# Gated cross-attention and routed squared-ReLU feed-forward block over eight sequences

A Trainium2 kernel in raw Bass, and a series of changes to it. Each change is traced through the code, then its result is given.

The kernel processes eight sequences as four pairs: layer norm, cross-attention with a gated residual, then a squared-ReLU feed-forward part with a routed path and a second gated residual into `xall`. Sync issues the DMAs, PE the matmuls and transposes, scalar and vector empty the PSUM banks and split operands into high and low parts, and gpsimd prepares `ident`, the inverse deviations and `xg`. Two shared PSUM banks are handed round as numbered fills: `g_full` counts fills written by PE and `g_done` counts fills consumed. Everything else is ordered by explicit semaphores, nine of which start at 2 through vector's `credit` memsets. The last loop updates `xall` pair by pair, and sync stores each pair once `out_ready` has counted its two updates.

## The inputs

The reference program's inputs, by name, type and shape:

~~~text
x: float32 [8, 128, 512]
ctx_4096: float32 [8, 128, 512]
g_xattn: float32 [1]
g_ffn: float32 [1]
L0_xattn_Wq: float32 [512, 512]
L0_xattn_Wk: float32 [512, 128]
L0_xattn_Wv: float32 [512, 128]
L0_xattn_Wo: float32 [512, 512]
L0_ffn_gate_w: float32 [512, 8]
L0_ffn_up_w: float32 [512, 1024]
L0_ffn_down_w: float32 [1024, 512]
L0_ffn_fc1_w: float32 [512, 256]
L0_ffn_fc2_w: float32 [256, 512]
L0_ffn_expert_w: float32 [256, 256]
L0_ffn_ln_gamma: float32 [512]
L0_ffn_ln_beta: float32 [512]
~~~

## The kernel

This version passes the check below. Parts that the changes do not touch are left out, as marked.

~~~python
from contextlib import ExitStack
import concourse.bass as bass
from concourse import mybir
FP32 = mybir.dt.float32
FP32R = mybir.dt.float32r
ALU = mybir.AluOpType
ACT = mybir.ActivationFunctionType
AX = mybir.AxisListType
P = 128
NSEQ = 8
SEQ = 128
D = 512
KT = D // P
HEADS, KV, HD = 32, 8, 16
GROUP = HEADS // KV
NPAIR = HEADS // 2
PAIRS = NSEQ // 2
T = 2 * SEQ
KVD = KV * HD
INT, LAT, NE = 1024, 256, 8
MT = INT // P
LT = LAT // P
STACK = 3 * 2 * HD
MAXROWS = 4
OWN2 = 7
SCALE = float(HD) ** -0.5
EPS = 1e-5
class Fill:
    def __init__(self, number, loop=0):
        self.bank, self.before, self.loop = number % 2, number // 2, loop
    def full(self):
        return self.before + 1 + self.loop
    def earlier(self):
        return self.before + self.loop
FIRST = ["xT0", "xT1", "cT0", "cT1", "q0", "q1", "k", "K0", "K1", "K2", "K3", "V", "mT0"]
BODY = ["xT0", "xT1", "mT1", "cT0", "cT1", "q0", "q1", "k", "K0", "K1", "K2", "K3", "V", "o0", "mT0", "o1"]
LAST = ["mT1", "eT", "ef0", "ef1", "o0", "o1"]
SPLIT = ["xT0", "xT1", "cT0", "cT1", "q0", "q1", "k"]
WEIGH_AFTER = {5: 0, 8: 1, 12: 2}
def fill_first(name):
    return Fill(FIRST.index(name))
def fill_body(name, i):
    return Fill(len(FIRST) + BODY.index(name), i * (len(BODY) // 2))
def fill_last(name):
    return Fill(len(FIRST) + len(BODY) * (PAIRS - 1) + LAST.index(name))
def flamingo_block(nc, x, ctx, g_attn, g_ffn, Wq, Wk, Wv, Wo, gate_w, up_w, down_w, fc1_w, fc2_w,
                   expert_w, gamma, beta, out):
    stack = ExitStack()
    with stack:
        def sb(name, shape, dt=FP32):
            return stack.enter_context(nc.sbuf_tensor(name, shape, dt))
        def sem(name):
            return stack.enter_context(nc.semaphore(name))
        store = sb("store", [P, 28736], FP32R)
        taken = [0]
        def part(cols, at=None):
            at = taken[0] if at is None else at
            taken[0] = max(taken[0], at + cols)
            return at
        def view(at, *dims):
            n = 1
            for d in dims:
                n *= d
            v = store[:, at:at + n]
            names = "abcde"[:len(dims)]
            if len(dims) > 1:
                v = v.rearrange(f"p ({' '.join(names)}) -> p {' '.join(names)}",
                                **{names[j]: dims[j] for j in range(1, len(dims))})
            return v
# ... lines 70 to 102 left out
        raw = sb("raw", [P, 5120])
        raw2 = sb("raw2", [P, 1568])
        expT = sb("expT", [P, LT, LAT])
        over = probs[:, :, :, :, :].rearrange("p u j e t -> p (u j e t)").rearrange("p (n b d) -> p n b d", n=4, b=2)
        relu, hfull, ysum = over[:, 0], over[:, 1], over[:, 2]
        scaled = over[:, 3]
        xg = sb("xg", [P, 2, D])
        gammab = sb("gammab", [P, D])
        betab = sb("betab", [P, D])
        top8 = sb("top8", [P, 2, 8])
        rw = sb("rw", [P, 2])
        mv2 = sb("mv2", [P, 2, 2])
        credit = sb("credit", [P, 18])
        st2 = sb("st2", [P, 2, 6])
        vare2 = sb("vare2", [P, 2])
        rstd2 = sb("rstd2", [P, 2])
        nbias2 = sb("nbias2", [P, 2])
        mx = sb("mx", [P, 2, NPAIR, 2])
        negmax = sb("negmax", [P, 2, MAXROWS, NPAIR])
        maxT = sb("maxT", [MAXROWS * NPAIR, 2, P], FP32R)
        ident = sb("ident", [P, P])
        parity = sb("parity", [P, 2])
        maxsel = sb("maxsel", [P, 2])
        stats = sb("stats", [P, NSEQ, 6])
        mv = sb("mv", [P, NSEQ, 2])
# ... lines 128 to 133 left out
        def bank(name):
            return stack.enter_context(nc.psum_tensor(name, [P, 512], FP32))
# ... lines 136 to 161 left out
        up_hi, up_lo, down_hi, down_lo = sem("up_hi"), sem("up_lo"), sem("down_hi"), sem("down_lo")
        small_lo = sem("small_lo")
        affine_ready = sem("affine_ready")
        x2n_ready, x2_full, x2_hi, x2_lo = sem("x2n_ready"), sem("x2_full"), sem("x2_hi"), sem("x2_lo")
        up_full, up_free, h_full, h_hi, h_lo = sem("up_full"), sem("up_free"), sem("h_full"), sem("h_hi"), sem("h_lo")
        lat_full, lat_hi, lat_lo, logits_full, rw_ready = (
            sem("lat_full"), sem("lat_hi"), sem("lat_lo"), sem("logits_full"), sem("rw_ready"))
        down_full, y_ready, routed_full, routed_scaled = (
            sem("down_full"), sem("y_ready"), sem("routed_full"), sem("routed_scaled"))
        var2_ready, rstd2_ready, xg_ready, out_ready = (
            sem("var2_ready"), sem("rstd2_ready"), sem("xg_ready"), sem("out_ready"))
        own2 = sem("own2")
        own = sem("own")
        def raw_view(t, at, n):
            return t[:, at:at + KT * n].rearrange("p (k n) -> p k n", k=KT)
        def wait_apart(eng, signal, value):
            eng.wait_ge(ident_ready, 1)
            eng.wait_ge(signal, value)
        block = stack.enter_context(nc.Block())
        @block.sync
        def _(sp):
            x_v = x.rearrange("s t d -> t s d")
            sp.dma_start(xall[:, 0:2, :], x_v[:, 0:2, :]).then_inc(x0_in, 16)
            sp.dma_start(raw[:, 0:2048].rearrange("p (k n) -> p k n", k=KT),
                         Wq.rearrange("(k p) n -> p k n", p=P)).then_inc(wq_in, 16)
            sp.dma_start(ctxb[:, :, :], ctx[0:2].rearrange("s t d -> t s d")).then_inc(ctx_in, 16)
            sp.dma_start(raw[:, 2048:2560].rearrange("p (k n) -> p k n", k=KT),
                         Wk.rearrange("(k p) n -> p k n", p=P)).then_inc(wkv_in, 16)
            sp.dma_start(raw[:, 2560:3072].rearrange("p (k n) -> p k n", k=KT),
                         Wv.rearrange("(k p) n -> p k n", p=P)).then_inc(wkv_in, 16)
            sp.dma_start(xall[:, 2:NSEQ, :], x_v[:, 2:NSEQ, :]).then_inc(xrest_in, 16)
            wo_v = Wo.rearrange("(hh j pp r) n -> hh pp j r n", hh=2, j=4, pp=2)
            for hh in range(2):
                for pp in range(2):
                    kt = 2 * hh + pp
                    sp.dma_start(raw[:, 3072 + kt * D:3072 + (kt + 1) * D], wo_v[hh, pp]).then_inc(wo_in, 16)
            sp.dma_start(gates[:, 0:1], g_attn.rearrange("(a b) -> a b", a=1).to_broadcast([P, 1])).then_inc(gates_in, 16)
            sp.dma_start(gates[:, 1:2], g_ffn.rearrange("(a b) -> a b", a=1).to_broadcast([P, 1])).then_inc(gates_in, 16)
            def load_ctx(i, F):
                f = F("cT1")
                sp.wait_ge(g_full[f.bank], f.full())
                sp.dma_start(ctxb[:, :, :], ctx[bass.ds(2 * i, 2)].rearrange("s t d -> t s d")).then_inc(ctx_in, 16)
            def stack_q(b, F, st_done):
                for name in ("q0", "q1"):
                    f = F(name)
                    sp.wait_ge(g_done[f.bank], f.full())
                if st_done is not None:
                    sp.wait_ge(st_full, st_done)
                for term, src in enumerate((0, 0, 1)):
                    for strip in range(4):
                        sp.dma_start(
                            qs[32 * term:32 * term + 32, b, strip:NPAIR:4, :].bitcast(FP32),
                            qT[32 * strip:32 * strip + 32, src, :, b * SEQ:(b + 1) * SEQ].bitcast(FP32),
                        ).then_inc(q_stacked[b], 16)
            def stack_max(b, F):
                f = F(f"mT{b}")
                sp.wait_ge(g_done[f.bank], f.full())
                for r in range(MAXROWS):
                    sp.dma_start(qs[STACK + r:STACK + r + 1, b, :, :].bitcast(FP32),
                                 maxT[r * NPAIR:(r + 1) * NPAIR, b, :].bitcast(FP32)).then_inc(max_stacked[b], 16)
            load_ctx(1, fill_first)
            stack_q(0, fill_first, None)
            stack_q(1, fill_first, None)
            stack_max(0, fill_first)
            sp.wait_ge(wq_lo, 1)
            sp.wait_ge(wkv_lo, 2)
            sp.wait_ge(wo_lo, 1)
            sp.dma_start(raw[:, 0:KT * INT].rearrange("p (k n) -> p k n", k=KT),
                         up_w.rearrange("(k p) n -> p k n", p=P)).then_inc(up_in, 16)
# ... lines 231 to 240 left out
            def body(i, more):
                def F(name):
                    return fill_body(name, i)
                stack_max(1, F)
                stack_q(0, F, 16 * i + 8)
                if more: load_ctx(i + 2, F)
                stack_q(1, F, 16 * i + 16)
                stack_max(0, F)
            with sp.Fori(0, PAIRS - 2) as i:
                body(i, True)
            body(PAIRS - 2, False)
            stack_max(1, fill_last)
            sp.wait_ge(up_hi, 5)
            sp.wait_ge(up_lo, 5)
            sp.dma_start(raw[:, 0:MT * D].rearrange("p (k n) -> p k n", k=MT),
                         down_w.rearrange("(k p) n -> p k n", p=P)).then_inc(down_in, 16)
            with sp.Fori(0, PAIRS) as i:
                sp.wait_ge(out_ready, 2 * i + 2 + 2)
                sp.dma_start(out[bass.ds(2 * i, 2)].rearrange("s t d -> t s d"),
                             xall[:, bass.ds(2 * i, 2), :]).then_inc(stored, 16)
            sp.wait_ge(stored, 16 * PAIRS)
        @block.gpsimd
        def _(pool):
            nc.gpsimd.memset(ident[:, :], 0.0).then_inc(ident_zero, 1)
            pool.wait_ge(ident_zero, 1)
            nc.gpsimd.affine_select(out=ident[:, :], in_=ident[:, :], compare_op=ALU.not_equal, fill=1.0,
                                    base=0, pattern=[[-1, P]], channel_multiplier=1).then_inc(ident_ready, 1)
            nc.gpsimd.memset(mhalf[:, :], -0.5).then_inc(pool_const, 1)
            nc.gpsimd.memset(onepad[:, :], 0.0).then_inc(pool_const, 1)
            pool.wait_ge(pool_const, 2)
            nc.gpsimd.memset(onepad[:, HD:2 * HD], 1.0).then_inc(pool_const, 1)
            nc.gpsimd.memset(vpad[:, :, :, :], 0.0).then_inc(pool_const, 1)
            pool.wait_ge(var_ready, 1)
            nc.gpsimd.tensor_tensor(rstd[:, 0:2], vare[:, 0:2], mhalf[:, 0:2], ALU.pow).then_inc(rstd_ready, 1)
            pool.wait_ge(var_ready, 2)
            nc.gpsimd.tensor_tensor(rstd[:, 2:NSEQ], vare[:, 2:NSEQ], mhalf[:, 2:NSEQ], ALU.pow).then_inc(rstd_ready, 1)
            pool.wait_ge(wo_in, 64)
            pool.wait_ge(wo_hi, 1)
            nc.gpsimd.tensor_tensor(wo[:, 1], raw_view(raw, 3072, D), wo[:, 0].bitcast(FP32),
                                    ALU.subtract).then_inc(wo_lo, 1)
            pool.wait_ge(affine_in, 32)
            pool.wait_ge(tanh_ready, 1)
            for t in (gammab, betab):
                nc.gpsimd.tensor_scalar(t[:, :], t[:, :], tgates[:, 1:2], None, ALU.mult).then_inc(affine_ready, 1)
            def inverse_std(value):
                pool.wait_ge(var2_ready, value)
                nc.gpsimd.tensor_tensor(rstd2[:, :], vare2[:, :], mhalf[:, 0:2], ALU.pow).then_inc(rstd2_ready, 1)
            def body(i, more):
                pool.wait_ge(affine_ready, 2)
                for b in range(2):
                    pool.wait_ge(out_ready, 2 * i + b + 1)
                    nc.gpsimd.tensor_tensor(xg[:, b:b + 1, :], xall[:, bass.ds(2 * i + b, 1), :],
                                            betab[:, :].unsqueeze(1), ALU.add).then_inc(xg_ready, 1)
                if more:
                    inverse_std(2 * i + 2)
                inverse_std(2 * i + (3 if more else 2))
            inverse_std(1)
            for k in range(MT // 2, MT):
                pool.wait_ge(down_hi, k + 1)
                nc.gpsimd.tensor_tensor(down[:, 1, k, :], raw[:, k * D:(k + 1) * D], down[:, 0, k, :].bitcast(FP32),
                                        ALU.subtract).then_inc(down_lo, 1)
            f = fill_last("o1")
            pool.wait_ge(g_done[f.bank], f.full())
            with pool.Fori(0, PAIRS - 1) as i:
                body(i, True)
            body(PAIRS - 1, False)
        @block.scalar
        def _(act):
            act.wait_ge(wq_in, 16)
            nc.scalar.activation(wq[:, 0], raw_view(raw, 0, D), ACT.Copy).then_inc(wq_hi, 1)
            act.wait_ge(wkv_in, 32)
            nc.scalar.activation(wk[:, 0], raw_view(raw, 2048, KVD), ACT.Copy).then_inc(wkv_hi, 1)
            nc.scalar.activation(wv[:, 0], raw_view(raw, 2560, KVD), ACT.Copy).then_inc(wkv_hi, 1)
            def take_hi(name, F, dst, src_cols=512):
                f = F(name)
                act.wait_ge(g_full[f.bank], f.full())
                nc.scalar.activation(dst, g_bank[f.bank][:, 0:src_cols] if len(dst.shape) == 2 else
                                     g_bank[f.bank][:, 0:src_cols].rearrange("p (k t) -> p k t", k=dst.shape[1]),
                                     ACT.Copy).then_inc(g_hi, 1)
            def hi_of(name, F):
                if name[:2] in ("xT", "cT"):
                    b = int(name[2])
                    take_hi(name, F, (xT if name[0] == "x" else cT)[:, 0, :, b * SEQ:(b + 1) * SEQ])
                elif name[0] == "q":
                    m = 2 * int(name[1])
                    take_hi(name, F, qT[:, 0, m:m + 2, :])
                elif name == "k":
                    take_hi(name, F, kT[:, 0, :], T)
            def spread_k(n, F):
                f = F(f"K{n}")
                act.wait_ge(g_full[f.bank], f.full())
                for par in range(2):
                    last = nc.scalar.activation(
                        ks[0:STACK, :, 2 * n:2 * n + 2, par, :],
                        g_bank[f.bank][0:STACK, :].rearrange("p (h s t) -> p s h t", h=2, s=2),
                        ACT.Copy, scale=parity[0:STACK, par:par + 1])
                last.then_inc(g_done[f.bank], 1)
            def take_v(F):
                f = F("V")
                act.wait_ge(g_full[f.bank], f.full())
                nc.scalar.activation(vpad[:, :, :, HD:2 * HD],
                                     g_bank[f.bank][:, 0:T].rearrange("p (s h d) -> p s h d", s=2, h=KV),
                                     ACT.Copy).then_inc(g_done[f.bank], 1)
            def take_max(b, F):
                f = F(f"mT{b}")
                act.wait_ge(g_full[f.bank], f.full())
                nc.scalar.activation(maxT[:, b, :], g_bank[f.bank][0:MAXROWS * NPAIR, 0:P],
                                     ACT.Copy).then_inc(g_done[f.bank], 1)
            def exp_step(i, t):
                act.wait_ge(st_full, 16 * i + t + 1)
                g = t // 4
                if t % 4 == 0:
                    act.wait_ge(weighed, 4 * i + g + 1)
                nc.scalar.activation(probs[:, g % 2, t % 4, :, :],
                                     st_bank[t % 2][:, :].rearrange("p (a b) -> p a b", a=2),
                                     ACT.Exp, scale=SCALE).then_inc(st_free, 1)
# ... lines 357 to 369 left out
                def F(name):
                    return fill_body(name, i)
# ... lines 372 to 388 left out
            for t in range(16):
# ... lines 390 to 405 left out
                if t == 9:
                    f = fill_last("eT")
                    act.wait_ge(g_full[f.bank], f.full())
                    nc.scalar.activation(expT[:, :, :], g_bank[f.bank][:, :].rearrange("p (k n) -> p k n", k=LT),
                                         ACT.Copy).then_inc(g_done[f.bank], 1)
                if t in (11, 12):
                    f = fill_last(f"ef{t - 11}")
                    act.wait_ge(g_full[f.bank], f.full())
                    nc.scalar.activation(ef[:, 0, t - 11, :], g_bank[f.bank][:, :], ACT.Copy).then_inc(g_hi, 1)
            def x2_hi_part(i, b):
                act.wait_ge(x2_full, 2 * i + b + 1)
                nc.scalar.activation(x2T[:, 0, :, b * SEQ:(b + 1) * SEQ],
                                     st_bank[b][:, :].rearrange("p (k t) -> p k t", k=KT), ACT.Copy).then_inc(x2_hi, 1)
            for b in range(2):
                x2_hi_part(0, b)
            act.wait_ge(down_in, 16)
            act.wait_ge(st_full, 16 * PAIRS)
            for k in range(MT):
                nc.scalar.activation(down[:, 0, k, :], raw[:, k * D:(k + 1) * D], ACT.Copy).then_inc(down_hi, 1)
            def ffn(i, more):
                for u in range(MT // 2):
                    act.wait_ge(up_full, 4 * i + u + 1)
                    nc.scalar.activation(relu[:, u % 2, :], s_bank[u % 2][:, :], ACT.Relu).then_inc(up_free, 1)
                    act.wait_ge(up_free, 4 * i + u + 1 + 2)
                    act.wait_ge(h_lo, 4 * i + u + 1)
                    nc.scalar.activation(hfull[:, u % 2, :], relu[:, u % 2, :], ACT.Square).then_inc(h_full, 1)
                act.wait_ge(lat_full, i + 1)
# ... lines 433 to 437 left out
                for b in range(2):
                    act.wait_ge(routed_full, 2 * i + b + 1)
                    act.wait_ge(rw_ready, i + 1)
                    act.wait_ge(y_ready, 2 * i + b + 1)
                    nc.scalar.activation(scaled[:, b, :], o_bank[b][:, :], ACT.Copy,
                                         scale=rw[:, b:b + 1]).then_inc(routed_scaled, 1)
            with act.Fori(0, PAIRS - 1) as i:
                ffn(i, True)
            ffn(PAIRS - 1, False)
        @block.vector
        def _(dve):
            count = [0]
            def mine(ins):
                count[0] += 1
                ins.then_inc(own, 1)
                dve.wait_ge(own, count[0])
            nc.vector.memset(store[:, a_sel:a_sel + 2 * KV * STACK].bitcast(FP32), 0.0).then_inc(own, 1)
            count[0] += 1
            for n, free in enumerate((s_free, st_free, o_free, weighed, up_free, h_lo, y_ready, routed_scaled, out_ready)):
                for m in range(2):
                    nc.vector.memset(credit[:, 2 * n + m:2 * n + m + 1], 0.0).then_inc(free, 1)
            def ln_stats(lo, hi, which):
                for s in range(lo, hi):
                    last = nc.vector.bn_stats(stats[:, s, :], xall[:, s, :])
                mine(last)
                for s in range(lo, hi):
                    last = nc.vector.bn_aggr(mv[:, s, :], stats[:, s, :])
                mine(last)
                nc.vector.tensor_scalar(vare[:, lo:hi], mv[:, lo:hi, 1], EPS, None, ALU.add).then_inc(var_ready, 1)
                dve.wait_ge(rstd_ready, which)
                mine(nc.vector.scalar_tensor_tensor(out=nbias[:, lo:hi], in0=mv[:, lo:hi, 0], scalar=-1.0,
                                                    in1=rstd[:, lo:hi], op0=ALU.mult, op1=ALU.mult))
            def normalize(i):
                for b in range(2):
                    nc.vector.tensor_scalar(xn[:, b:b + 1, :], xall[:, bass.ds(2 * i + b, 1), :],
                                            rstd_col(rstd, i, b), rstd_col(nbias, i, b),
                                            ALU.mult, ALU.add).then_inc(xn_ready, 1)
            def rstd_col(t, i, b):
                return t[:, bass.ds(2 * i + b, 1)]
            def take_lo(name, F, a):
# ... lines 478 to 488 left out
                else:
                    dst, hi, src = kT[:, 1, :], kT[:, 0, :], g_bank[f.bank][:, 0:T]
                nc.vector.tensor_tensor(dst, src, hi.bitcast(FP32), ALU.subtract).then_inc(g_done[f.bank], 1)
            def spread_k(n, F):
                f = F(f"K{n}")
                dve.wait_ge(g_full[f.bank], f.full())
                for par in range(2):
                    last = nc.vector.tensor_scalar(
                        ks[0:STACK, :, 2 * n:2 * n + 2, par, :],
                        g_bank[f.bank][0:STACK, :].rearrange("p (h s t) -> p s h t", h=2, s=2),
                        parity[0:STACK, par:par + 1], None, ALU.mult)
                last.then_inc(g_done[f.bank], 1)
            def row_max(i, s):
                dve.wait_ge(s_full, 16 * i + s + 1)
                b, h = s // 8, s % 8
                nc.vector.reduce_max(mx[:, b, 2 * h:2 * h + 2, :],
                                     s_bank[s % 2][:, :].rearrange("p (a e k) -> p a e k", a=2, e=2),
                                     AX.X).then_inc(s_free, 1)
            def split_max(i, b):
                dve.wait_ge(s_free, 16 * i + 8 * b + 8 + 2)
                v = negmax[:, b].rearrange("p (e l) n -> p e l n", e=2)
                m = mx[:, b].rearrange("p n e -> p e n")
                nc.vector.tensor_scalar(v[:, :, 0, :].bitcast(FP32R), m, -1.0, None, ALU.mult).then_inc(max_split, 1)
                dve.wait_ge(max_split, 4 * i + 2 * b + 1)
                nc.vector.scalar_tensor_tensor(out=v[:, :, 1, :].bitcast(FP32R), in0=m, scalar=-1.0,
                                               in1=v[:, :, 0, :], op0=ALU.mult, op1=ALU.subtract).then_inc(max_split, 1)
# ... lines 515 to 528 left out
            def add_attention(i, b, F):
                f = F(f"o{b}")
                dve.wait_ge(g_full[f.bank], f.full())
                xb = xall[:, bass.ds(2 * i + b, 1), :].rearrange("p a d -> p (a d)")
                nc.vector.scalar_tensor_tensor(out=xb, in0=g_bank[f.bank][:, :], scalar=tgates[:, 0:1], in1=xb,
                                               op0=ALU.mult, op1=ALU.add).then_inc(g_done[f.bank], 1)
# ... lines 535 to 559 left out
            dve.wait_ge(wkv_hi, 2)
            nc.vector.tensor_tensor(wk[:, 1], raw_view(raw, 2048, KVD), wk[:, 0].bitcast(FP32), ALU.subtract).then_inc(wkv_lo, 1)
            nc.vector.tensor_tensor(wv[:, 1], raw_view(raw, 2560, KVD), wv[:, 0].bitcast(FP32), ALU.subtract).then_inc(wkv_lo, 1)
            for name in SPLIT:
                take_lo(name, fill_first, 0)
# ... lines 565 to 574 left out
                def F(name):
                    return fill_body(name, i)
# ... lines 577 to 588 left out
                head_outputs(i, 3)
                spread_k(3, F)
                for s in range(16):
                    row_max(i + 1, s)
                    if s == 3: add_attention(i, 0, F)
                    if s == 7: split_max(i + 1, 0)
                    if s == 11: add_attention(i, 1, F)
                split_max(i + 1, 1)
            seen = [0]
            def chained(ins, i):
                seen[0] += 1
                ins.then_inc(own2, 1)
                wait_apart(dve, own2, OWN2 * i + seen[0])
            def inverse_std(src, i, which):
                for b in range(2):
                    last = nc.vector.bn_stats(st2[:, b, :], src(b))
                chained(last, i)
                for b in range(2):
                    last = nc.vector.bn_aggr(mv2[:, b, :], st2[:, b, :])
                chained(last, i)
                nc.vector.tensor_scalar(vare2[:, :], mv2[:, :, 1], EPS, None, ALU.add).then_inc(var2_ready, 1)
                dve.wait_ge(rstd2_ready, which)
            def normalize2(i, which, a):
                inverse_std(lambda b: xall[:, bass.ds(2 * a + b, 1), :].rearrange("p a d -> p (a d)"), i, which)
                chained(nc.vector.scalar_tensor_tensor(out=nbias2[:, :], in0=mv2[:, :, 0], scalar=-1.0,
                                                       in1=rstd2[:, :], op0=ALU.mult, op1=ALU.mult), i)
                for b in range(2):
                    nc.vector.tensor_scalar(xn[:, b:b + 1, :], xall[:, bass.ds(2 * a + b, 1), :],
                                            rstd2[:, b:b + 1], nbias2[:, b:b + 1],
                                            ALU.mult, ALU.add).then_inc(x2n_ready, 1)
            def x2_lo_part(i, b):
                dve.wait_ge(x2_hi, 2 * i + b + 1)
                nc.vector.tensor_tensor(x2T[:, 1, :, b * SEQ:(b + 1) * SEQ],
                                        st_bank[b][:, :].rearrange("p (k t) -> p k t", k=KT),
                                        x2T[:, 0, :, b * SEQ:(b + 1) * SEQ].bitcast(FP32),
                                        ALU.subtract).then_inc(x2_lo, 1)
            normalize2(0, 1, 0)
            head_outputs(PAIRS - 1, 0)
            for k in range(KT):
                dve.wait_ge(up_hi, k + 1)
                nc.vector.tensor_tensor(up[:, 1, k, :], raw[:, k * INT:(k + 1) * INT],
                                        up[:, 0, k, :].bitcast(FP32), ALU.subtract).then_inc(up_lo, 1)
                if k == 1: head_outputs(PAIRS - 1, 1)
            dve.wait_ge(up_hi, 5)
            nc.vector.tensor_tensor(fc1[:, 1], raw_view(raw, KT * INT, LAT), fc1[:, 0].bitcast(FP32),
                                    ALU.subtract).then_inc(up_lo, 1)
            nc.vector.tensor_tensor(gw[:, 1], raw_view(raw2, 1536, NE), gw[:, 0].bitcast(FP32),
                                    ALU.subtract).then_inc(small_lo, 1)
            head_outputs(PAIRS - 1, 2)
            for l in range(LT):
                f = fill_last(f"ef{l}")
                dve.wait_ge(g_hi, len(SPLIT) * PAIRS + l + 1)
                nc.vector.tensor_tensor(ef[:, 1, l, :], g_bank[f.bank][:, :], ef[:, 0, l, :].bitcast(FP32),
                                        ALU.subtract).then_inc(g_done[f.bank], 1)
            head_outputs(PAIRS - 1, 3)
            for b in range(2):
# ... lines 645 to 647 left out
            for k in range(MT // 2):
                dve.wait_ge(down_hi, k + 1)
                nc.vector.tensor_tensor(down[:, 1, k, :], raw[:, k * D:(k + 1) * D], down[:, 0, k, :].bitcast(FP32),
                                        ALU.subtract).then_inc(down_lo, 1)
            start2 = seen[0]
            def ffn(i, more):
                seen[0] = start2
                if more:
                    normalize2(i, 2 * i + 2, i + 1)
                for u in range(MT // 2):
                    dve.wait_ge(h_full, 4 * i + u + 1)
                    src = hfull[:, u % 2, :].rearrange("p (m t) -> p m t", m=2)
                    nc.vector.tensor_copy(hT[:, 0, 2 * u:2 * u + 2, :], src).then_inc(h_hi, 1)
                    dve.wait_ge(h_hi, 4 * i + u + 1)
                    nc.vector.tensor_tensor(hT[:, 1, 2 * u:2 * u + 2, :], src,
                                            hT[:, 0, 2 * u:2 * u + 2, :].bitcast(FP32), ALU.subtract).then_inc(h_lo, 1)
                dve.wait_ge(lat_hi, i + 1)
                nc.vector.tensor_tensor(latT[:, 1], o_bank[0][:, :].rearrange("p (k t) -> p k t", k=LT),
                                        latT[:, 0].bitcast(FP32), ALU.subtract).then_inc(lat_lo, 1)
                wait_apart(dve, logits_full, i + 1)
                for b in range(2):
                    last = nc.vector.max(top8[:, b, :], o_bank[1][:, b * NE:(b + 1) * NE])
                chained(last, i)
                nc.vector.tensor_tensor(rw[:, :], top8[:, :, 0], top8[:, :, 1], ALU.add).then_inc(rw_ready, 1)
                if more:
                    for b in range(2):
                        x2_lo_part(i + 1, b)
                for b in range(2):
                    dve.wait_ge(down_full, 2 * i + b + 1)
                    dve.wait_ge(routed_scaled, 2 * i + b + 1 + 2)
                    nc.vector.tensor_tensor(ysum[:, b, :], g_bank[b][:, :], scaled[:, b, :], ALU.add).then_inc(y_ready, 1)
                dve.wait_ge(y_ready, 2 * i + 2 + 2)
                inverse_std(lambda b: ysum[:, b, :], i, 2 * i + (3 if more else 2))
                dve.wait_ge(affine_ready, 2)
# ... lines 682 to 686 left out
                for b in range(2):
                    nc.vector.scalar_tensor_tensor(out=xall[:, bass.ds(2 * i + b, 1), :].rearrange("p a d -> p (a d)"),
                                                   in0=ysum[:, b, :], scalar=rstd2[:, b:b + 1], in1=xg[:, b, :],
                                                   op0=ALU.mult, op1=ALU.add).then_inc(out_ready, 1)
            with dve.Fori(0, PAIRS - 1) as i:
                ffn(i, True)
# ... lines 693 to 695 left out
        def _(pe):
            def claim(name, F):
                f = F(name)
                if not (isinstance(f.earlier(), int) and f.earlier() == 0):
                    pe.wait_ge(g_done[f.bank], f.earlier())
                return f
            def ready(name, F):
                f = F(name)
                pe.wait_ge(g_done[f.bank], f.full())
            def transposed(name, F, src):
                f = claim(name, F)
                for k in range(KT):
                    last = nc.tensor.transpose(g_bank[f.bank][:, k * P:(k + 1) * P], src[:, k * P:(k + 1) * P],
                                               ident[:, :])
                last.then_inc(g_full[f.bank], 1)
            def three(dst, lhs, rhs, tiles):
                n = 0
                for k in range(tiles):
                    for a, c in ((0, 0), (0, 1), (1, 0)):
                        last = nc.tensor.matmul(dst, lhs(a, k), rhs(c, k), start=(n == 0), stop=(n == 3 * tiles - 1))
                        n += 1
                return last
            def project_q(n, F):
                f = claim(f"q{n}", F)
                for m in range(2):
                    cols = (2 * n + m) * P
                    last = three(g_bank[f.bank][:, m * T:(m + 1) * T], lambda a, k: wq[:, a, k, cols:cols + P],
                                 lambda c, k: xT[:, c, k, :], KT)
                last.then_inc(g_full[f.bank], 1)
            def project_k(F):
                f = claim("k", F)
                three(g_bank[f.bank][:, 0:T], lambda a, k: wk[:, a, k, :], lambda c, k: cT[:, c, k, :],
                      KT).then_inc(g_full[f.bank], 1)
            def project_v(F):
                f = claim("V", F)
                for b in range(2):
                    last = three(g_bank[f.bank][:, b * KVD:(b + 1) * KVD],
                                 lambda a, k: cT[:, a, k, b * SEQ:(b + 1) * SEQ], lambda c, k: wv[:, c, k, :], KT)
                last.then_inc(g_full[f.bank], 1)
            def select_k(n, F):
                f = claim(f"K{n}", F)
                for h in range(2):
                    dst = g_bank[f.bank][0:STACK, h * T:(h + 1) * T]
                    nc.tensor.matmul(dst, sel[:, 0, 2 * n + h, :], kT[:, 0, :], start=True, stop=False)
                    last = nc.tensor.matmul(dst, sel[:, 1, 2 * n + h, :], kT[:, 1, :], start=False, stop=True)
                last.then_inc(g_full[f.bank], 1)
            def scores(i, s):
                b, h = s // 8, s % 8
                pe.wait_ge(s_free, 16 * i + s + 1)
                for p in range(2):
                    last = nc.tensor.matmul(s_bank[s % 2][:, p * T:(p + 1) * T], qs[0:STACK, b, 2 * h + p, :],
                                            ks[0:STACK, b, h, :, :], start=True, stop=True)
                last.then_inc(s_full, 1)
            def transpose_max(i, b, F):
                f = claim(f"mT{b}", F)
                wait_apart(pe, max_split, 4 * i + 2 * b + 2)
                nc.tensor.transpose(g_bank[f.bank][0:MAXROWS * NPAIR, 0:P],
                                    negmax[:, b].rearrange("p r n -> p (r n)"), ident[:, :]).then_inc(g_full[f.bank], 1)
            def scores_t(i, t):
                b, h = t // 8, t % 8
                if h == 0:
                    pe.wait_ge(max_stacked[b], 16 * MAXROWS * (i + 1))
                pe.wait_ge(st_free, 16 * i + t + 1)
                for par in range(2):
                    last = nc.tensor.matmul(st_bank[t % 2][:, par * T:(par + 1) * T],
                                            ks[0:STACK + MAXROWS, b, h, par, :],
                                            qs[0:STACK + MAXROWS, b, 2 * h:2 * h + 2, :], start=True, stop=True)
                last.then_inc(st_full, 1)
            def weigh_values(i, g):
                b, hh = g // 2, g % 2
                bank = o_bank[g % 2]
                pe.wait_ge(st_free, 16 * i + 4 * g + 4 + 2)
                pe.wait_ge(o_free, 4 * i + g + 1)
                for what in range(2):
                    for par in range(2):
                        for j in range(4):
                            lo = HD * (1 - par)
                            w = vpad[:, b, 4 * hh + j, lo:lo + 2 * HD] if what == 0 else onepad[:, lo:lo + 2 * HD]
                            last = nc.tensor.matmul(bank[32 * j:32 * j + 32, what * T:(what + 1) * T], w,
                                                    probs[:, g % 2, j, par, :], start=(par == 0), stop=(par == 1),
                                                    tile_position=(0, 32 * j))
                last.then_inc(weighed, 1)
            def project_out(i, b, F):
                f = claim(f"o{b}", F)
                pe.wait_ge(oT_lo, 4 * i + 2 * b + 2)
                three(g_bank[f.bank][:, :], lambda a, k: oT[:, a, k, b * SEQ:(b + 1) * SEQ],
                      lambda c, k: wo[:, c, k, :], KT).then_inc(g_full[f.bank], 1)
            pe.wait_ge(ident_ready, 1)
            for b in range(2):
                pe.wait_ge(xn_ready, b + 1)
# ... lines 786 to 812 left out
                def F(name):
                    return fill_body(name, i)
# ... lines 815 to 857 left out
            def transpose_x2(i, b):
                pe.wait_ge(x2n_ready, 2 * i + b + 1)
                for k in range(KT):
                    last = nc.tensor.transpose(st_bank[b][:, k * P:(k + 1) * P], xn[:, b, k * P:(k + 1) * P], ident[:, :])
                last.then_inc(x2_full, 1)
# ... lines 863 to 930 left out
_INS = ['x', 'ctx_4096', 'g_xattn', 'g_ffn', 'L0_xattn_Wq', 'L0_xattn_Wk', 'L0_xattn_Wv', 'L0_xattn_Wo',
        'L0_ffn_gate_w', 'L0_ffn_up_w', 'L0_ffn_down_w', 'L0_ffn_fc1_w', 'L0_ffn_fc2_w', 'L0_ffn_expert_w',
        'L0_ffn_ln_gamma', 'L0_ffn_ln_beta']
_OUT = ((8, 128, 512), 'float32')
def kernel(**inputs):
# ... lines 936 to 940 left out
    for name in _INS:
        a = _np.ascontiguousarray(inputs[name])
        arrays[f"in_{name}_dram"] = a
        args.append(nc.dram_tensor(f"in_{name}_dram", a.shape, mybir.dt.from_np(a.dtype), kind="ExternalInput").ap())
    args.append(nc.dram_tensor("out_0_dram", _OUT[0], mybir.dt.from_np(_np.dtype(_OUT[1])), kind="ExternalOutput").ap())
# ... lines 946 to 949 left out
~~~

## The check

Each version is built for the chip and then run in the instruction-level simulator with its race detector on. The run must end, and the outputs must be finite and agree with the reference within bounds. A version can fail by a data race (a PSUM bank conflict among them), a semaphore race, a deadlock, NaN or inf, wrong values, a read of memory that it has not written, or a refusal by the build. The simulator fills memory that was never written with NaN and refuses most reads of bytes that still belong to an earlier tile.

## Change 1, to the kernel above

~~~diff
--- before.py
+++ after.py
@@ -174,9 +174,6 @@
         own = sem("own")
         def raw_view(t, at, n):
             return t[:, at:at + KT * n].rearrange("p (k n) -> p k n", k=KT)
-        def wait_apart(eng, signal, value):
-            eng.wait_ge(ident_ready, 1)
-            eng.wait_ge(signal, value)
         block = stack.enter_context(nc.Block())
         @block.sync
         def _(sp):
@@ -288,7 +285,6 @@
             def body(i, more):
                 pool.wait_ge(affine_ready, 2)
                 for b in range(2):
-                    pool.wait_ge(out_ready, 2 * i + b + 1)
                     nc.gpsimd.tensor_tensor(xg[:, b:b + 1, :], xall[:, bass.ds(2 * i + b, 1), :],
                                             betab[:, :].unsqueeze(1), ALU.add).then_inc(xg_ready, 1)
                 if more:
@@ -598,7 +594,7 @@
             def chained(ins, i):
                 seen[0] += 1
                 ins.then_inc(own2, 1)
-                wait_apart(dve, own2, OWN2 * i + seen[0])
+                dve.wait_ge(own2, OWN2 * i + seen[0])
             def inverse_std(src, i, which):
                 for b in range(2):
                     last = nc.vector.bn_stats(st2[:, b, :], src(b))
@@ -664,7 +660,7 @@
                 dve.wait_ge(lat_hi, i + 1)
                 nc.vector.tensor_tensor(latT[:, 1], o_bank[0][:, :].rearrange("p (k t) -> p k t", k=LT),
                                         latT[:, 0].bitcast(FP32), ALU.subtract).then_inc(lat_lo, 1)
-                wait_apart(dve, logits_full, i + 1)
+                dve.wait_ge(logits_full, i + 1)
                 for b in range(2):
                     last = nc.vector.max(top8[:, b, :], o_bank[1][:, b * NE:(b + 1) * NE])
                 chained(last, i)
@@ -748,7 +744,7 @@
                 last.then_inc(s_full, 1)
             def transpose_max(i, b, F):
                 f = claim(f"mT{b}", F)
-                wait_apart(pe, max_split, 4 * i + 2 * b + 2)
+                pe.wait_ge(max_split, 4 * i + 2 * b + 2)
                 nc.tensor.transpose(g_bank[f.bank][0:MAXROWS * NPAIR, 0:P],
                                     negmax[:, b].rearrange("p r n -> p (r n)"), ident[:, :]).then_inc(g_full[f.bank], 1)
             def scores_t(i, t):
~~~

The change deletes `wait_apart`, leaving its three callers with the plain wait on their own semaphore, and drops gpsimd's wait on `out_ready` before it fills `xg`. Two things are to be checked: whether `transpose_max` and vector's `chained` and `logits_full` waits stay ordered without `ident_ready`, and whether each `xg[:, b]` is rewritten only after vector's `xall` update for the earlier pair has read it.

PE's instruction stream opens with `pe.wait_ge(ident_ready, 1)`, and `ident_ready` rises on the `affine_select` that finishes `ident`. `transpose_max` comes later in that stream, and its `max_split` wait still covers `negmax`. On vector, `chained` orders small statistics tiles and the `logits_full` wait orders the read of `o_bank[1]`; neither uses `ident`. The first place holds.

`out_ready` starts at 2 from the `credit` memsets and rises once per `xall` update in vector's `ffn`. The deleted wait asked for `2 * i + b + 1`, so filling `xg[:, 0]` for pair 1 needed 3, the first update of pair 0. Now `pool.wait_ge(affine_ready, 2)`, long met, is all that stands at the top of gpsimd's `body`.

Body 0 ends in `inverse_std(3)`, whose `pow` raises `rstd2_ready` to 3. Vector waits for that 3 before it issues the pair 0 updates with `in1=xg[:, b, :]`. After the same `pow`, gpsimd enters body 1 and writes `xg[:, 0]`. That write and vector's pair 0 read are unordered, a race on `xg`.

Verdict: it fails with a data race.

Result: the version failed with a data race.

~~~text
RaceCondition: Single-core race (core 0)
READ(xg) without proper synchronization with prior op WRITE(xg) which is Pool instruction #26, but this READ is only synchronized with Pool instructions through #25.
Prior Instruction I-294 :  PL TensorTensor out=[dt.float32@xg_set:[[1024, 128], [1, 512]]] in=[dt.float32@xall_set:R[Pool_tmp_301][[4096, 128], [1, 512]], dt.float32@betab_set:[[512, 128], [1, 512]]] op=AluOpType.add  update:S[xg_ready]++1
[cut]
~~~

## Change 2, to the kernel above

~~~diff
--- before.py
+++ after.py
@@ -112,7 +112,7 @@
         top8 = sb("top8", [P, 2, 8])
         rw = sb("rw", [P, 2])
         mv2 = sb("mv2", [P, 2, 2])
-        credit = sb("credit", [P, 18])
+        credit = sb("credit", [P, 1])
         st2 = sb("st2", [P, 2, 6])
         vare2 = sb("vare2", [P, 2])
         rstd2 = sb("rstd2", [P, 2])
@@ -174,9 +174,6 @@
         own = sem("own")
         def raw_view(t, at, n):
             return t[:, at:at + KT * n].rearrange("p (k n) -> p k n", k=KT)
-        def wait_apart(eng, signal, value):
-            eng.wait_ge(ident_ready, 1)
-            eng.wait_ge(signal, value)
         block = stack.enter_context(nc.Block())
         @block.sync
         def _(sp):
@@ -282,23 +279,22 @@
             pool.wait_ge(tanh_ready, 1)
             for t in (gammab, betab):
                 nc.gpsimd.tensor_scalar(t[:, :], t[:, :], tgates[:, 1:2], None, ALU.mult).then_inc(affine_ready, 1)
+            pool.wait_ge(down_hi, 8)
+            for k in range(MT // 2, MT):
+                nc.gpsimd.tensor_tensor(down[:, 1, k, :], raw[:, k * D:(k + 1) * D], down[:, 0, k, :].bitcast(FP32),
+                                        ALU.subtract).then_inc(down_lo, 1)
             def inverse_std(value):
                 pool.wait_ge(var2_ready, value)
                 nc.gpsimd.tensor_tensor(rstd2[:, :], vare2[:, :], mhalf[:, 0:2], ALU.pow).then_inc(rstd2_ready, 1)
             def body(i, more):
                 pool.wait_ge(affine_ready, 2)
                 for b in range(2):
-                    pool.wait_ge(out_ready, 2 * i + b + 1)
                     nc.gpsimd.tensor_tensor(xg[:, b:b + 1, :], xall[:, bass.ds(2 * i + b, 1), :],
                                             betab[:, :].unsqueeze(1), ALU.add).then_inc(xg_ready, 1)
                 if more:
                     inverse_std(2 * i + 2)
                 inverse_std(2 * i + (3 if more else 2))
             inverse_std(1)
-            for k in range(MT // 2, MT):
-                pool.wait_ge(down_hi, k + 1)
-                nc.gpsimd.tensor_tensor(down[:, 1, k, :], raw[:, k * D:(k + 1) * D], down[:, 0, k, :].bitcast(FP32),
-                                        ALU.subtract).then_inc(down_lo, 1)
             f = fill_last("o1")
             pool.wait_ge(g_done[f.bank], f.full())
             with pool.Fori(0, PAIRS - 1) as i:
@@ -453,9 +449,9 @@
                 dve.wait_ge(own, count[0])
             nc.vector.memset(store[:, a_sel:a_sel + 2 * KV * STACK].bitcast(FP32), 0.0).then_inc(own, 1)
             count[0] += 1
-            for n, free in enumerate((s_free, st_free, o_free, weighed, up_free, h_lo, y_ready, routed_scaled, out_ready)):
-                for m in range(2):
-                    nc.vector.memset(credit[:, 2 * n + m:2 * n + m + 1], 0.0).then_inc(free, 1)
+            for free in (s_free, st_free, o_free, weighed, up_free, h_lo, y_ready, routed_scaled):
+                for _ in range(2):
+                    nc.vector.memset(credit[:, :], 0.0).then_inc(free, 1)
             def ln_stats(lo, hi, which):
                 for s in range(lo, hi):
                     last = nc.vector.bn_stats(stats[:, s, :], xall[:, s, :])
@@ -598,7 +594,7 @@
             def chained(ins, i):
                 seen[0] += 1
                 ins.then_inc(own2, 1)
-                wait_apart(dve, own2, OWN2 * i + seen[0])
+                dve.wait_ge(own2, OWN2 * i + seen[0])
             def inverse_std(src, i, which):
                 for b in range(2):
                     last = nc.vector.bn_stats(st2[:, b, :], src(b))
@@ -664,7 +660,7 @@
                 dve.wait_ge(lat_hi, i + 1)
                 nc.vector.tensor_tensor(latT[:, 1], o_bank[0][:, :].rearrange("p (k t) -> p k t", k=LT),
                                         latT[:, 0].bitcast(FP32), ALU.subtract).then_inc(lat_lo, 1)
-                wait_apart(dve, logits_full, i + 1)
+                dve.wait_ge(logits_full, i + 1)
                 for b in range(2):
                     last = nc.vector.max(top8[:, b, :], o_bank[1][:, b * NE:(b + 1) * NE])
                 chained(last, i)
@@ -748,7 +744,7 @@
                 last.then_inc(s_full, 1)
             def transpose_max(i, b, F):
                 f = claim(f"mT{b}", F)
-                wait_apart(pe, max_split, 4 * i + 2 * b + 2)
+                pe.wait_ge(max_split, 4 * i + 2 * b + 2)
                 nc.tensor.transpose(g_bank[f.bank][0:MAXROWS * NPAIR, 0:P],
                                     negmax[:, b].rearrange("p r n -> p (r n)"), ident[:, :]).then_inc(g_full[f.bank], 1)
             def scores_t(i, t):
~~~

The change shrinks `credit` to one column, drops the `out_ready` credits and gpsimd's wait on them, replaces `wait_apart` with plain waits, and moves gpsimd's `down_lo` loop ahead of `inverse_std(1)`. Two things are to be checked: whether `out_ready` reaches every value that sync's store loop waits for, and whether `down_hi` can reach 8 before gpsimd has run `inverse_std(1)`.

With its two credits gone, `out_ready` counts the `xall` updates in vector's `ffn`: 2 per pair, 8 in all. Sync still waits for `2 * i + 2 + 2`, which is 10 at `i` = 3, so the last store cannot issue. Scalar raises `down_hi` after `x2_hi_part(0, b)`, which needs `x2_full` from `transpose_x2`. That needs `x2n_ready` from `normalize2(0, 1, 0)`, which needs `rstd2_ready` from `inverse_std(1)`, now behind `pool.wait_ge(down_hi, 8)`. Both places are deadlocks.

An earlier fault is met first, at the head of vector's stream. The loop there issues 8 times 2, or 16, memsets of `credit[:, :]`, now one column, each raising a semaphore in `free` with no wait by vector in between. Formerly 18 memsets had 18 separate columns.

The Trainium skill's page "VectorE: DVE Perf Modes" says the drain between Vector instructions is a start-to-start gap, not a visibility fence. The second memset therefore rewrites `credit` unordered with the first, a write-write race. Both store 0.0, so a chip would keep the same bytes; this breaks the detector's rule.

Verdict: it fails with a data race.

Result: the version failed with a data race.

~~~text
RaceCondition: Single-core race (core 0)
WRITE(credit) without proper synchronization with prior op WRITE(credit) which is DVE instruction #2, but this WRITE is only synchronized with DVE instructions through #0.
Prior Instruction I-670 : DVE Memset out=[dt.float32@credit_set:[[1, 128], [1, 1]]] mode=Const constant=0  update:S[s_free]++1
Current Instruction I-671 : DVE Memset out=[dt.float32@credit_set:[[1, 128], [1, 1]]] mode=Const constant=0  update:S[s_free]++1
~~~

## Change 3, to the kernel above

~~~diff
--- before.py
+++ after.py
@@ -171,12 +171,13 @@
         var2_ready, rstd2_ready, xg_ready, out_ready = (
             sem("var2_ready"), sem("rstd2_ready"), sem("xg_ready"), sem("out_ready"))
         own2 = sem("own2")
+        waited = sem("waited")
         own = sem("own")
         def raw_view(t, at, n):
             return t[:, at:at + KT * n].rearrange("p (k n) -> p k n", k=KT)
         def wait_apart(eng, signal, value):
-            eng.wait_ge(ident_ready, 1)
             eng.wait_ge(signal, value)
+            eng.sem_inc(waited, 1)
         block = stack.enter_context(nc.Block())
         @block.sync
         def _(sp):
@@ -199,14 +200,14 @@
             sp.dma_start(gates[:, 1:2], g_ffn.rearrange("(a b) -> a b", a=1).to_broadcast([P, 1])).then_inc(gates_in, 16)
             def load_ctx(i, F):
                 f = F("cT1")
-                sp.wait_ge(g_full[f.bank], f.full())
+                wait_apart(sp, g_full[f.bank], f.full())
                 sp.dma_start(ctxb[:, :, :], ctx[bass.ds(2 * i, 2)].rearrange("s t d -> t s d")).then_inc(ctx_in, 16)
             def stack_q(b, F, st_done):
                 for name in ("q0", "q1"):
                     f = F(name)
-                    sp.wait_ge(g_done[f.bank], f.full())
+                    wait_apart(sp, g_done[f.bank], f.full())
                 if st_done is not None:
-                    sp.wait_ge(st_full, st_done)
+                    wait_apart(sp, st_full, st_done)
                 for term, src in enumerate((0, 0, 1)):
                     for strip in range(4):
                         sp.dma_start(
@@ -255,7 +256,7 @@
             sp.dma_start(raw[:, 0:MT * D].rearrange("p (k n) -> p k n", k=MT),
                          down_w.rearrange("(k p) n -> p k n", p=P)).then_inc(down_in, 16)
             with sp.Fori(0, PAIRS) as i:
-                sp.wait_ge(out_ready, 2 * i + 2 + 2)
+                wait_apart(sp, out_ready, 2 * i + 2 + 2)
                 sp.dma_start(out[bass.ds(2 * i, 2)].rearrange("s t d -> t s d"),
                              xall[:, bass.ds(2 * i, 2), :]).then_inc(stored, 16)
             sp.wait_ge(stored, 16 * PAIRS)
~~~

The change makes `wait_apart` wait on its signal and then increment a new semaphore, `waited`, instead of waiting on `ident_ready`, and uses it for sync's waits in `load_ctx`, `stack_q` and the store loop. Two things are to be checked: whether `waited` can be incremented from several engines without any ordering resting on it, and whether each signal wait still precedes the DMAs it guards.

The diff mentions `waited` in its declaration and in `eng.sem_inc(waited, 1)`; it adds no wait on it. Sync, vector and PE each run the increment after passing their own signal, so neither its total nor the interleaving of three engines releases anything. Several engines raising one semaphore is already normal here: `st_free` rises from vector's `credit` memsets and from scalar's `exp_step`. The lost `ident_ready` wait mattered for `transpose_max` alone, and `pe.wait_ge(ident_ready, 1)` opens PE's stream.

`eng.wait_ge(signal, value)` is the first statement of `wait_apart`, and every guarded `dma_start` follows the call. The Trainium skill's page "DMA: Bandwidth & Descriptors" places a semaphore wait on the issuing sequencer, before dispatch. The values are unchanged: `load_ctx` needs the `cT1` fill, count 2 at first and 9 + 8 * `i` in the loop. `stack_q` needs fills `q0` and `q1`, and in the loop `st_full`, before its 12 DMAs. The store needs 2 credits plus 2 * (`i` + 1) updates, so both rows of pair `i` are final before they are read.

Verdict: it passes the check.

Result: the version passed the check.

## Change 4, on top of change 3

~~~diff
--- before.py
+++ after.py
@@ -177,7 +177,7 @@
             return t[:, at:at + KT * n].rearrange("p (k n) -> p k n", k=KT)
         def wait_apart(eng, signal, value):
             eng.wait_ge(signal, value)
-            eng.sem_inc(waited, 1)
+            eng.wait_ge(ident_ready, 1)
         block = stack.enter_context(nc.Block())
         @block.sync
         def _(sp):
@@ -216,7 +216,7 @@
                         ).then_inc(q_stacked[b], 16)
             def stack_max(b, F):
                 f = F(f"mT{b}")
-                sp.wait_ge(g_done[f.bank], f.full())
+                wait_apart(sp, g_done[f.bank], f.full())
                 for r in range(MAXROWS):
                     sp.dma_start(qs[STACK + r:STACK + r + 1, b, :, :].bitcast(FP32),
                                  maxT[r * NPAIR:(r + 1) * NPAIR, b, :].bitcast(FP32)).then_inc(max_stacked[b], 16)
~~~

The change makes `wait_apart` end with a wait on `ident_ready` instead of an increment of `waited`, and uses it for the `g_done` wait in `stack_max`. Two things are to be checked: whether `ident_ready` reaches 1 without depending on any engine that now waits for it, and whether the `maxT` copy counted by `g_done` is complete before the DMAs of `stack_max` read it.

gpsimd's stream begins with the memset of `ident`, `pool.wait_ge(ident_zero, 1)` on that memset, and the `affine_select` that raises `ident_ready`. No DMA and no other engine's semaphore stands before it, and gpsimd's block does not call `wait_apart`. The engines that now wait, sync, vector and PE, are therefore not needed for `ident_ready` to reach 1, and no circle can form. The version it starts from incremented `waited` at this point; the diff puts no wait on that semaphore.

Scalar's `take_max` writes `maxT[:, b, :]`, and that same activation raises `g_done[f.bank]` on completion. `mT0` has index 12 in `FIRST`, so it is on bank 0 with 6 fills before it, and `f.full()` is 7. `claim` makes PE wait for `f.earlier()` before refilling a bank, so the seventh count belongs to `mT0`. For `mT1` in body 0 the number is 15, bank 1, count 8, by the same formula. `wait_apart` tests this count first, and sync issues the `MAXROWS` = 4 DMAs after both waits, so each reads finished rows.

Verdict: it passes the check.

Result: the version passed the check.

## Change 5, to the kernel above

~~~diff
--- before.py
+++ after.py
@@ -199,7 +199,7 @@
             sp.dma_start(gates[:, 1:2], g_ffn.rearrange("(a b) -> a b", a=1).to_broadcast([P, 1])).then_inc(gates_in, 16)
             def load_ctx(i, F):
                 f = F("cT1")
-                sp.wait_ge(g_full[f.bank], f.full())
+                wait_apart(sp, g_full[f.bank], f.full())
                 sp.dma_start(ctxb[:, :, :], ctx[bass.ds(2 * i, 2)].rearrange("s t d -> t s d")).then_inc(ctx_in, 16)
             def stack_q(b, F, st_done):
                 for name in ("q0", "q1"):
~~~

The change routes sync's wait in `load_ctx` through `wait_apart`, so that a wait on `ident_ready` is added to the wait on `g_full`. Two things are to be checked: whether gpsimd raises `ident_ready` without needing anything sync issues after that wait, and whether the `g_full` wait for `cT1` still keeps the DMA from overwriting `ctxb` before its transposes have read it.

gpsimd raises `ident_ready` with its third statement: a memset of `ident`, a wait on that memset through `ident_zero`, then `affine_select`. None of these reads a DMA's data or waits for sync. When sync meets the first `load_ctx(1, fill_first)` it has already issued the loads of `x`, `ctx` and the attention weights, so these inputs of PE and vector do not stand behind the added wait either. The added wait ends without anything that stands behind it on sync's queue.

`wait_apart` keeps `eng.wait_ge(signal, value)`, so the `ctxb` DMA is still issued behind it. `cT1` has index 3 in `FIRST`: bank 1, one fill before it, `f.full()` = 2. In the loop its number is 17 + 16 * `i`, giving 9 + 8 * `i`. `transposed` attaches the `g_full` increment to the last of a fill's four transposes, and the Trainium skill's page "TensorE: Matmul & The Clock Gate" states that matmuls complete in program order. The count therefore covers all four reads of the `cT1` fill and, since `FIRST` and `BODY` list `cT0` just ahead of `cT1`, those of the `cT0` fill, and the DMA waits for the same bank and value as in the kernel above.

Verdict: it passes the check.

Result: the version passed the check.
